# A change to a kernel

A Trainium2 kernel in Tile. Each change is traced through the code before it is run; then its result is given, and at the end why.

## The inputs

The reference program's inputs, by name, type and shape:

~~~text
x: float32 [4, 64, 256, 256]
L0_conv_c1_w: float32 [64, 64, 3, 3]
L0_conv_c1_b: float32 [64]
L0_conv_c2_w: float32 [128, 64]
L0_conv_c2_b: float32 [128]
L0_conv_sh_w: float32 [64, 1, 1, 3]
L0_conv_sh_b: float32 [64]
L0_conv_sv_w: float32 [64, 1, 3, 1]
L0_conv_sv_b: float32 [64]
L0_conv_gate_w: float32 [3, 64]
L0_conv_e0_w1: float32 [2, 64]
L0_conv_e0_b1: float32 [2]
L0_conv_e0_w2: float32 [2, 64]
L0_conv_e0_b2: float32 [2]
L0_conv_e0_w3: float32 [64, 2]
L0_conv_e0_b3: float32 [64]
L0_conv_e1_w1: float32 [4, 64]
L0_conv_e1_b1: float32 [4]
L0_conv_e1_w2: float32 [4, 64]
L0_conv_e1_b2: float32 [4]
L0_conv_e1_w3: float32 [64, 4]
L0_conv_e1_b3: float32 [64]
L0_conv_e2_w1: float32 [8, 64]
L0_conv_e2_b1: float32 [8]
L0_conv_e2_w2: float32 [8, 64]
L0_conv_e2_b2: float32 [8]
L0_conv_e2_w3: float32 [64, 8]
L0_conv_e2_b3: float32 [64]
L0_conv_proj_w: float32 [64, 64]
L0_conv_proj_b: float32 [64]
L1_conv_w1: float32 [64, 64, 3, 3]
L1_conv_b1: float32 [64]
L1_conv_gamma1: float32 [64]
L1_conv_beta1: float32 [64]
L1_conv_w2: float32 [64, 64, 3, 3]
L1_conv_b2: float32 [64]
L1_conv_gamma2: float32 [64]
L1_conv_beta2: float32 [64]
~~~

## The kernel

This version passes the check below.

~~~python
from collections import defaultdict
from contextlib import ExitStack
from itertools import zip_longest
import concourse.bass as bass
import concourse.tile as tile
from concourse import bass_isa, mybir
from concourse._compat import with_exitstack
F32 = mybir.dt.float32
F32R = mybir.dt.float32r
AF = mybir.ActivationFunctionType
ALU = mybir.AluOpType
AX = mybir.AxisListType
PSUM = bass.MemoryType.PSUM
DRAM = bass.MemoryType.DRAM
B, C, H, W = 4, 64, 256, 256
P = 128
NPAIR = H // 2
NSKEW = NPAIR + 1
PW = W + 2
GP = 2
GF = GP * W
NG = NPAIR // GP
NOCT = NG // 2
CG = 4
CPAIR = CG * GP
NCH = NG // CG
LOWS = (2, 4, 8)
NLOW = sum(LOWS)
GN_EPS = 1e-5
BN_EPS = 1e-5
KEEP = 14
QMAX = 127.0
ROUND = 12582912.0
@with_exitstack
def conv_preact_kernel(ctx: ExitStack, tc: tile.TileContext, io, col128, colset, col64):
    nc = tc.nc
    x_s = io["x"].rearrange("b c (two r) w -> b (c two) (r w)", two=2)
    out_v = io["out"].rearrange("b c (r two) w -> b two c r w", two=2)
    const = ctx.enter_context(tc.tile_pool(name="const", bufs=1))
    stat = ctx.enter_context(tc.tile_pool(name="stat", bufs=2))
    ring = ctx.enter_context(tc.tile_pool(name="ring", bufs=3))
    psum = ctx.enter_context(tc.tile_pool(name="psum", bufs=1, space=PSUM))
    dram = ctx.enter_context(tc.tile_pool(name="dram", bufs=1, space=DRAM))
    BANKS = {"c": 2, "a": 2, "p": 2, "k": 2}
    def bank(tag, name):
        return psum.tile([P, GP, W], F32, tag=tag, name=name, bufs=BANKS[tag])
    t1_d = [dram.tile([P, NPAIR, W], F32, name=f"t1_d{b}") for b in range(B)]
    y_d = [dram.tile([P, NPAIR, W], F32, name=f"y_d{b}") for b in range(B)]
    y_v = [t.rearrange("(par c) (q half) w -> half par c q w", par=2, half=2) for t in y_d]
    h1_d = [dram.tile([P, NSKEW, W], F32, name=f"h1_d{b}") for b in range(B)]
    h2_d = [dram.tile([P, NPAIR, W], F32, name=f"h2_d{b}") for b in range(B)]
    def flat(t):
        return t.rearrange("p a b -> p (a b)")
    def chunk_in(name):
        return ring.tile([P, CPAIR + 3, PW], F32, tag="in", name=name)
    def dense_in(name, n):
        return flat(chunk_in(name))[:, 0 : n * W].rearrange("p (a b) -> p a b", b=W)
    layers = ExitStack()
    def split_tiles(pool, name):
        tiles = [
            [pool.tile([P, CPAIR + 1, PW], F32R, name=f"half_{name}{i}{j}", bufs=1) for j in range(2)]
            for i in range(2)
        ]
        for t in (*tiles[0], *tiles[1]):
            nc.gpsimd.memset(t.bitcast(F32)[:, :, 0 : PW : PW - 1], 0.0)
        return tiles
    halves = split_tiles(layers.enter_context(tc.tile_pool(name="halves1", bufs=1)), "1")
    work = layers.enter_context(tc.tile_pool(name="work", bufs=2))
    def chunk_out(name, tag, bufs):
        return work.tile([P, CPAIR, W], F32, tag=tag, name=name, bufs=bufs)
    low = work.tile([P, NG // 4, GF], F32, name="low", bufs=1)
    plan = defaultdict(list)
    def at(step, order, call, *args):
        plan[step, order].append((call, args))
    eps = const.tile([P, 1], F32, name="eps")
    nc.vector.memset(eps, GN_EPS)
    eps_bn = const.tile([P, 1], F32, name="eps_bn")
    nc.vector.memset(eps_bn, BN_EPS)
    ones = const.tile([P, P], F32, name="ones")
    nc.vector.memset(ones, 1.0)
    zeros = const.tile([P, PW], F32, name="zeros")
    nc.vector.memset(zeros, 0.0)
    m128 = const.tile([P, io["m128"].shape[1]], F32, name="m128")
    def c128(name):
        return m128[:, col128[name][0] : col128[name][1]]
    def conv_weights(w):
        return w.rearrange("p (k m o) -> p k m o", k=3, m=2)
    def column(name, n=1):
        return const.tile([P, n], F32, name=name)
    av = const.tile([P, 3, C], F32, name="av")
    sv_sum, sh_sum, sh_bias, tap_bias = (column(n) for n in ("sv_sum", "sh_sum", "sh_bias", "tap_bias"))
    end, ends = column("end", 2), column("ends", 2)
    outer = const.tile([P, 2, W], F32, name="outer")
    wk = const.tile([P, 2, 2, 32], F32, name="wk")
    both = const.tile([P, P], F32, name="both")
    k_bias = column("k_bias")
    pw3 = const.tile([P, C], F32, name="pw3")
    pb3 = column("pb3", 3)
    wq = {n: const.tile([P, 6 * P], F32R, name=f"{n}_q") for n in ("w1", "w2")}
    w_scale = {n: column(f"scale_{n}") for n in ("w1", "w2")}
    sh = c128("sh")
    def weights():
        mset_t = chunk_out("mset", "o", 3)
        mset = flat(mset_t)[:, 0 : io["mset"].shape[1]]
        nc.sync.dma_start(mset, io["mset"])
        m64_t = chunk_out("m64", "o", 3)
        m64 = flat(m64_t)[0:C, 0 : io["m64"].shape[1]]
        nc.sync.dma_start(m64, io["m64"])
        def cset(name):
            return mset[:, colset[name][0] : colset[name][1]]
        def c64(name):
            return m64[:, col64[name][0] : col64[name][1]]
        nc.vector.tensor_tensor(flat(av), cset("c2_a"), cset("sv"), ALU.mult)
        nc.vector.tensor_reduce(sv_sum, c128("sv"), AX.X, ALU.add)
        nc.vector.tensor_reduce(sh_sum, sh, AX.X, ALU.add)
        nc.vector.tensor_scalar(sh_bias, sh_sum, c128("c2_ba"), c128("sh_b"), ALU.mult, ALU.add)
        nc.vector.tensor_scalar(tap_bias, sv_sum, sh_bias, c128("sv_b"), ALU.mult, ALU.add)
        for i in range(2):
            nc.vector.tensor_scalar(end[:, i : i + 1], sh[:, 2 * i : 2 * i + 1], c128("c2_ba"), None, ALU.mult)
        nc.vector.tensor_scalar(ends, end, sv_sum, None, ALU.mult)
        for i in range(2):
            o = outer[:, i, :]
            nc.vector.tensor_scalar(o, zeros[:, 0:W], sh_bias, None, ALU.add)
            nc.vector.tensor_tensor(o[:, 0 : W : W - 1], o[:, 0 : W : W - 1], end, ALU.subtract)
            nc.vector.tensor_scalar(o, o, c128("sv")[:, 2 * i : 2 * i + 1], None, ALU.mult)
        nc.vector.memset(wk, 0.0)
        ps = bank("k", "ps_wk")
        nc.tensor.matmul(ps[:, 0, 0:NLOW], c64("c2_k"), c64("w2_t")[:, 0:NLOW], start=True, stop=True)
        for s in range(2):
            half = slice(s * C, s * C + C)
            for i in range(2):
                o = 16 * (i ^ s)
                nc.vector.tensor_copy(wk[half, s, i, o : o + NLOW], ps[half, 0, 0:NLOW])
        nc.vector.memset(both, 0.0)
        ps = bank("p", "ps_kb")
        nc.tensor.matmul(ps[:, 0, 0:1], c64("w2_t"), c64("c2_bk"), start=True, stop=True)
        nc.vector.tensor_tensor(k_bias, ps[:, 0, 0:1], c128("e_b2"), ALU.add)
        ps = bank("k", "ps_pw3")
        nc.tensor.matmul(ps[:, 0, 0:C], c64("w3"), c64("proj_t")[:, 0:C], start=True, stop=True)
        nc.vector.tensor_copy(pw3, ps[:, 0, 0:C])
        ps = bank("p", "ps_pb3")
        nc.tensor.matmul(ps[:, 0, 0:3], c64("proj_t"), c64("b3"), start=True, stop=True)
        nc.vector.tensor_copy(pb3, ps[:, 0, 0:3])
        for name in ("w1", "w2"):
            w = cset(name)
            top = stat.tile([P, 1], F32, tag="s1", name=f"top_{name}")
            nc.vector.tensor_reduce(top, w, AX.X, ALU.max, apply_absolute_value=True)
            top_all = stat.tile([P, 1], F32, tag="s2", name=f"top_all_{name}")
            nc.gpsimd.partition_all_reduce(top_all, top, P, bass_isa.ReduceOp.max)
            scale = w_scale[name]
            nc.vector.tensor_scalar(scale, top_all, 1.0 / QMAX, None, ALU.mult)
            inv = stat.tile([P, 1], F32, tag="s3", name=f"inv_{name}")
            nc.vector.reciprocal(inv, scale)
            nc.vector.tensor_scalar(w, w, inv, ROUND, ALU.mult, ALU.add)
            nc.vector.tensor_scalar(w, w, ROUND, None, ALU.subtract)
            nc.vector.tensor_scalar(wq[name], w, QMAX, -QMAX, ALU.min, ALU.max)
    def combine(mv, n, avg, eps_t, out, name):
        mean = out[:, 0:1]
        ps = bank("k", f"ps_m_{name}")
        nc.tensor.matmul(ps[:, 0, 0:n], avg, mv[:, :, 0], start=True, stop=True)
        nc.vector.tensor_reduce(mean, ps[:, 0, 0:n], AX.X, ALU.add)
        nc.vector.tensor_scalar(mean, mean, 1.0 / n, None, ALU.mult)
        d = stat.tile([P, n], F32, tag="cd", name=f"d_{name}")
        nc.vector.tensor_scalar(d, mv[:, :, 0], mean, None, ALU.subtract)
        nc.vector.tensor_tensor(d, d, d, ALU.mult)
        nc.vector.tensor_tensor(d, d, mv[:, :, 1], ALU.add)
        yield
        ps = bank("p", f"ps_v_{name}")
        nc.tensor.matmul(ps[:, 0, 0:n], avg, d, start=True, stop=True)
        var = stat.tile([P, 1], F32, tag="cv", name=f"var_{name}")
        nc.vector.tensor_reduce(var, ps[:, 0, 0:n], AX.X, ALU.add)
        nc.scalar.activation(var, var, AF.Sqrt, bias=eps_t, scale=1.0 / n)
        nc.vector.reciprocal(out[:, 1:2], var)
    def group_norm(st, avg, out, name):
        mv = stat.tile([P, 1, 2], F32, tag="mv", name=f"mv_{name}")
        nc.vector.bn_aggr(mv[:, 0, :], flat(st))
        yield
        yield from combine(mv, 1, avg, eps, out, name)
    def convolve(ps, w, tiles, i, n, matrices=(0, 1)):
        w = conv_weights(w)
        terms = [(kx, m, t) for m in matrices for kx in range(3) for t in tiles]
        for j, (kx, m, t) in enumerate(terms):
            nc.tensor.matmul(
                ps[:, 0:n, :],
                w[:, kx, m, :],
                t[:, i + m : i + m + n, kx : kx + W],
                start=(j == 0),
                stop=(j == len(terms) - 1),
            )
    def prepare(halves, y, k, a=0, e=CPAIR + 1, do=("upper", "lower")):
        upper, lower = (t[:, a:e, 1 : 1 + W] for t in halves[k % 2])
        if "upper" in do:
            nc.scalar.activation(upper, y[:, a:e, :], AF.Copy)
        if "lower" in do:
            nc.vector.tensor_tensor(lower, y[:, a:e, :], upper.bitcast(F32), ALU.subtract)
    gn1, gn2, c1s, c1_bias = {}, {}, {}, {}
    bn1 = const.tile([P, B, 2], F32, name="bn1")
    bn2 = const.tile([P, B, 2], F32, name="bn2")
    st_x, x_in = {}, {}
    def stats_load(b, k, tag, bufs):
        x_in[b, k] = chunk_out(f"xs_in_{b}_{k}", tag, bufs)
        nc.sync.dma_start(flat(x_in[b, k]), x_s[b][:, k * CPAIR * W : (k + 1) * CPAIR * W])
    def stats_group(b, g):
        if g == 0:
            st_x[b] = stat.tile([P, NG, 6], F32, tag="st_x", name=f"st_x{b}")
        t = x_in[b, g // CG]
        i = g % CG * GP
        nc.vector.bn_stats(st_x[b][:, g, :], t[:, i : i + GP, :])
    def stats_end(b):
        own = stat.tile([P, 2], F32, tag="gx", name=f"gx_{b}")
        yield from group_norm(st_x.pop(b), c128("avgx"), own, f"x{b}")
        yield
        gn1[b] = stat.tile([P, 2], F32, tag="gn1", name=f"gn1_{b}")
        ps = bank("k", f"ps_gx_{b}")
        nc.tensor.matmul(ps[:, 0, 0:2], c128("from_x"), own, start=True, stop=True)
        nc.vector.tensor_copy(gn1[b], ps[:, 0, 0:2])
        c1s[b] = stat.tile([P, 3, 3, C], F32, tag="c1s", name=f"c1s_{b}")
        nc.vector.tensor_scalar(
            c1s[b].rearrange("p a b c -> p (a b c)"), c128("c1"), gn1[b][:, 1:2], None, ALU.mult
        )
        for half in (slice(0, C), slice(C, P)):
            nc.vector.tensor_reduce(both[half, half], c1s[b][half].rearrange("p a b c -> p c (a b)"), AX.X, ALU.add)
        yield
        ps = bank("p", f"ps_cb_{b}")
        nc.tensor.matmul(ps[:, 0, 0:1], both, gn1[b][:, 0:1], start=True, stop=True)
        c1_bias[b] = stat.tile([P, 1], F32, tag="c1b", name=f"c1b_{b}")
        nc.vector.tensor_tensor(c1_bias[b], c128("c1_b"), ps[:, 0, 0:1], ALU.subtract)
    xs_of, hs, xss, k_sb, pooled, open_c, open_a = {}, {}, {}, {}, {}, {}, {}
    finished = mybir.DependencyInfo(mybir.DependencyClass.Sync, mybir.DependencyReason.DATA)
    tick = column("tick")
    last, ticked = [], []
    def divide():
        ins = nc.gpsimd.memset(tick, 0.0)
        tc.add_manual_dep(ins.ins, last[0].ins.name, finished, reason="bank change")
        ticked[:] = [ins]
    def quarter(ps, out_half, in_half, w, rhs, at_out, **flags):
        o, i = (slice(h * C, h * C + C) for h in (out_half, in_half))
        ins = nc.tensor.matmul(ps[o, at_out[0] : at_out[1], :], w[i], rhs[i], **flags)
        if ticked:
            tc.add_manual_dep(ins.ins, ticked.pop().ins.name, finished, reason="bank change")
        last[:] = [ins]
    def rounds(*lists):
        for calls in zip_longest(*lists):
            for call in calls:
                if call:
                    quarter(*call[0], **call[1])
    def front_alloc(b, k):
        xs_of[b, k] = chunk_in(f"x_{b}_{k}")
    def front_load(b, k):
        x = xs_of[b, k]
        for half, slot, first, n in ((0, 2, 0, CG + 1), (0, 3, 1, CG), (1, 0, -1, CG + 1), (1, 3, 2, CG)):
            row = 2 * k * CPAIR + first
            if row < 0:
                row, slot, n = row + 4, slot + 2, n - 1
            n = min(n, (H - 1 - row) // 4 + 1)
            nc.sync.dma_start(
                x[half * C : half * C + C, slot : slot + 2 * n - 1 : 2, 1 : 1 + W],
                io["x"][b][:, row : row + 4 * n - 3 : 4, :],
            )
    def front_pad(b, k):
        x, mean = xs_of[b, k], gn1[b][:, 0:1]
        edges = zeros[:, 0 : 2 * CPAIR + 6].rearrange("p (a b) -> p a b", b=2)
        nc.gpsimd.tensor_scalar(x[:, :, 0 : PW : PW - 1], edges, mean, None, ALU.add)
        if k == 0:
            nc.gpsimd.tensor_scalar(x[C:P, 0, :], zeros[C:P], mean[C:P], None, ALU.add)
        if k == NCH - 1:
            nc.gpsimd.tensor_scalar(x[0:C, CPAIR + 2, :], zeros[0:C], mean[0:C], None, ALU.add)
    def conv_tile(b, n, t, in_half, first, last):
        ps, x = open_c[n, t], xs_of[b, n // 2]
        i = 4 * (n % 2) + 2
        terms = {
            (0, 0): ([(1, i), (2, i + 1)], [(0, i), (1, i + 1)]),
            (0, 1): ([(0, i - 2)], [(2, i + 1)]),
            (1, 0): ([(0, i + 1)], [(2, i + 2)]),
            (1, 1): ([(1, i + 1), (2, i)], [(0, i + 1), (1, i)]),
        }[t, in_half]
        lists = []
        for out_half in range(2):
            calls = [(ky, kx, slot) for ky, slot in terms[out_half] for kx in range(3)]
            lists.append(
                [
                    (
                        (ps, out_half, in_half, c1s[b][:, ky, kx, :], x[:, slot : slot + 3 : 2, kx : kx + W], (0, GP)),
                        dict(start=(first and i == 0), stop=(last and i == len(calls) - 1)),
                    )
                    for i, (ky, kx, slot) in enumerate(calls)
                ]
            )
        return lists
    def front_conv_a(b, n):
        if n == 0:
            pooled[b] = stat.tile([P, NG], F32, tag="pooled", name=f"pooled_{b}")
        for t in range(2):
            open_c[n, t] = bank("c", f"ps_c_{b}_{n}_{t}")
        rounds(*conv_tile(b, n, 0, 0, True, False), *conv_tile(b, n, 1, 1, True, False))
    def front_conv_b(b, n):
        rounds(*conv_tile(b, n, 1, 0, False, True), *conv_tile(b, n, 0, 1, False, True))
        for t in range(2):
            h = hs[b, n, t] = work.tile([P, GP, W], F32, tag=f"h{t}", name=f"h_{b}_{n}_{t}", bufs=5)
            nc.scalar.activation(flat(h), flat(open_c.pop((n, t))), AF.Gelu, bias=c1_bias[b])
    def taps_lists(b, n, slot, in_half, first, last):
        ps = open_a[n, slot]
        own = [(hs[b, n, t], (0, GP), 0) for t in range(2)]
        above = [(hs[b, n - 1, 1], (0, 1), 1)] if n > 0 else []
        above += [(hs[b, n, 1], (1, 2), 0)]
        below = [(hs[b, n, 0], (0, 1), 1)]
        below += [(hs[b, n + 1, 0], (1, 2), 0)] if n < NOCT - 1 else []
        terms = {
            (0, 0): ([(1, [own[0]])], [(1, [own[1]])]),
            (0, 1): ([(2, [own[0]]), (0, above)], [(0, [own[0]]), (2, [own[1]])]),
            (1, 0): ([(0, [own[1]]), (2, below)], [(0, [own[0]]), (2, [own[1]])]),
            (1, 1): ([(1, [own[1]])], [(1, [own[0]])]),
        }[slot, in_half]
        lists = []
        for out_half in range(2):
            calls = [(tap, *piece) for tap, pieces in terms[out_half] for piece in pieces]
            lists.append(
                [
                    (
                        (ps, out_half, in_half, av[:, tap, :], h[:, q : q + to[1] - to[0], :], to),
                        dict(start=(first and i == 0), stop=(last and i == len(calls) - 1)),
                    )
                    for i, (tap, h, to, q) in enumerate(calls)
                ]
            )
        return lists
    def front_taps_a(b, n):
        for slot in range(2):
            open_a[n, slot] = bank("a", f"ps_a_{b}_{n}_{slot}")
        rounds(*taps_lists(b, n, 1, 0, True, False), *taps_lists(b, n, 0, 1, True, False))
    def front_taps_b(b, n):
        rounds(*taps_lists(b, n, 0, 0, False, True), *taps_lists(b, n, 1, 1, False, True))
        for slot in range(2):
            ps = open_a.pop((n, slot))
            t = work.tile([P, GP, W], F32, tag="t", name=f"t_{b}_{n}_{slot}")
            nc.scalar.activation(flat(t), flat(ps), AF.Identity, bias=tap_bias, scale=sh[:, 1:2])
            nc.vector.scalar_tensor_tensor(
                t[:, :, 1:W], ps[:, :, 0 : W - 1], sh[:, 0:1], t[:, :, 1:W], ALU.mult, ALU.add
            )
            nc.vector.scalar_tensor_tensor(
                t[:, :, 0 : W - 1], ps[:, :, 1:W], sh[:, 2:3], t[:, :, 0 : W - 1], ALU.mult, ALU.add
            )
            nc.vector.tensor_tensor(
                t[:, :, 0 : W : W - 1],
                t[:, :, 0 : W : W - 1],
                ends.unsqueeze(1).to_broadcast([P, GP, 2]),
                ALU.subtract,
            )
            if (n, slot) in ((0, 0), (NOCT - 1, 1)):
                edge = t[0:C, slot, :]
                nc.vector.tensor_tensor(edge, edge, outer[0:C, slot, :], ALU.subtract)
            g = 2 * n + slot
            xss[b, g] = work.tile([P, GF], F32, tag="xs", name=f"xs_{b}_{g}", bufs=6)
            nc.scalar.activation(xss[b, g], flat(t), AF.Gelu, accum_out=pooled[b][:, g : g + 1])
    def front_k(b, j):
        ps = bank("k", f"ps_k_{b}_{j}")
        for t in range(2):
            for q in range(4):
                nc.tensor.matmul(
                    flat(ps)[32 * q : 32 * q + 32],
                    wk[:, q % 2, t, :],
                    flat(hs[b, 2 * j + q // 2, t]),
                    start=(t == 0),
                    stop=(t == 1),
                )
        k_sb[b, j] = work.tile([P, GF], F32, tag="k", name=f"k_{b}_{j}")
        nc.scalar.activation(k_sb[b, j], flat(ps), AF.Identity, bias=k_bias)
    def front_proj(b, n):
        pss = [bank("p", f"ps_p_{b}_{n}_{slot}") for slot in range(2)]
        proj = c128("proj")
        rounds(
            *(
                [((pss[i], i ^ s, i, proj, xss[b, 2 * n + s].rearrange("p (a b) -> p a b", b=W), (0, GP)), dict(start=True, stop=True))]
                for i in range(2)
                for s in range(2)
            )
        )
        k, i = n // 2, 4 * (n % 2) + 2
        for slot in range(2):
            t1 = xs_of[b, k][:, i + slot : i + slot + 3 : 2, 1 : 1 + W]
            nc.vector.tensor_tensor(t1, pss[slot], t1, ALU.add)
        if n % 2 == 1:
            nc.sync.dma_start(t1_d[b][:, k * CPAIR : (k + 1) * CPAIR, :], xs_of[b, k][:, 2 : CPAIR + 2, 1 : 1 + W])
    def front_q(b, j):
        ps = bank("k", f"ps_q_{b}_{j}")
        for q in range(4):
            nc.tensor.matmul(
                flat(ps)[32 * q : 32 * q + 32], c128("e_w1"), xss.pop((b, 4 * j + q)), start=True, stop=True
            )
        nc.vector.scalar_tensor_tensor(low[:, j, :], flat(ps), c128("e_b1"), k_sb.pop((b, j)), ALU.add, ALU.mult)
    wm, out_bias, ys, st_y = {}, {}, {}, {}
    def gate(b):
        psum_t = stat.tile([P, 1], F32, tag="s1", name=f"psum_{b}")
        nc.vector.tensor_reduce(psum_t, pooled.pop(b), AX.X, ALU.add)
        spread = stat.tile([P, P], F32, tag="spread", name=f"spread_{b}", bufs=1)
        nc.vector.tensor_scalar(spread, ones, psum_t, 1.0 / (H * W), ALU.mult, ALU.mult)
        yield
        ps = bank("k", f"ps_g_{b}")
        nc.tensor.matmul(ps[:, 0, 0:3], spread, c128("gate"), start=True, stop=True)
        lg = stat.tile([P, 3], F32, tag="lg", name=f"lg_{b}")
        nc.vector.tensor_copy(lg, ps[:, 0, 0:3])
        mx = stat.tile([P, 1], F32, tag="s2", name=f"mx_{b}")
        nc.vector.tensor_reduce(mx, lg, AX.X, ALU.max)
        nc.vector.tensor_scalar(lg, lg, mx, None, ALU.subtract)
        g = stat.tile([P, 3], F32, tag="gate", name=f"gate_{b}")
        nc.scalar.activation(g, lg, AF.Exp)
        tot = stat.tile([P, 1], F32, tag="s3", name=f"tot_{b}")
        nc.vector.tensor_reduce(tot, g, AX.X, ALU.add)
        nc.vector.reciprocal(tot, tot)
        nc.vector.tensor_scalar(g, g, tot, None, ALU.mult)
        keep = stat.tile([P, 3], F32, tag="keep", name=f"keep_{b}")
        beat = stat.tile([P, 2], F32, tag="beat", name=f"beat_{b}")
        for e in range(3):
            for n, o in enumerate(j for j in range(3) if j != e):
                nc.vector.tensor_tensor(
                    beat[:, n : n + 1], g[:, o : o + 1], g[:, e : e + 1], ALU.is_ge if o < e else ALU.is_gt
                )
            nc.vector.tensor_tensor(keep[:, e : e + 1], beat[:, 0:1], beat[:, 1:2], ALU.mult)
        nc.vector.tensor_scalar(keep, keep, -1.0, 1.0, ALU.mult, ALU.add)
        nc.vector.tensor_tensor(g, g, keep, ALU.mult)
        wm[b] = stat.tile([P, 4, C], F32, tag="wm", name=f"wm_{b}")
        for i in range(4):
            pick = stat.tile([P, 3], F32, tag="pick", name=f"pick_{b}_{i}")
            nc.vector.tensor_tensor(pick, g, c128(f"of_{i}"), ALU.mult)
            row = stat.tile([P, 1], F32, tag="row", name=f"row_{b}_{i}")
            nc.vector.tensor_reduce(row, pick, AX.X, ALU.add)
            nc.vector.tensor_scalar(wm[b][:, i, :], pw3, row, None, ALU.mult)
        pick = stat.tile([P, 3], F32, tag="pick", name=f"pick_{b}_b")
        nc.vector.tensor_tensor(pick, g, pb3, ALU.mult)
        out_bias[b] = stat.tile([P, 1], F32, tag="ob", name=f"ob_{b}")
        nc.vector.tensor_reduce(out_bias[b], pick, AX.X, ALU.add)
        nc.vector.tensor_tensor(out_bias[b], out_bias[b], c128("proj_b"), ALU.add)
    def out_load(b, k):
        ys[b, k] = chunk_out(f"y_{b}_{k}", "o", 3)
        nc.sync.dma_start(ys[b, k], t1_d[b][:, k * CPAIR : (k + 1) * CPAIR, :])
    def out_groups(b, j):
        if j == 0:
            st_y[b] = stat.tile([P, NG, 6], F32, tag="st_y", name=f"st_y{b}")
        k, slot = j // 2, j % 2
        pss = []
        for i in range(2):
            ps = bank("p", f"ps_o_{b}_{j}_{i}")
            rows = slice(i * C, i * C + C)
            w = wm[b][rows, 2 * slot : 2 * slot + 2, :]
            nc.tensor.matmul(flat(ps), flat(w), low[rows, k, :], start=True, stop=True)
            pss.append(ps)
        for i, ps in enumerate(pss):
            g = 2 * j + i
            y = ys[b, k][:, 4 * i + slot : 4 * i + slot + 3 : 2, :]
            nc.vector.scalar_tensor_tensor(y, ps, out_bias[b], y, ALU.add, ALU.add)
            nc.vector.bn_stats(st_y[b][:, g, :], y)
            if g % CG == CG - 1:
                y = ys.pop((b, k))
                for half in range(2):
                    for slot in range(2):
                        nc.sync.dma_start(
                            y_v[b][half, slot ^ half][:, k * CG : (k + 1) * CG],
                            y[half * C : half * C + C, slot : CPAIR - 1 + slot : 2],
                        )
    def out_end(b):
        gn2[b] = const.tile([P, 3], F32, name=f"gn2_{b}")
        yield from group_norm(st_y.pop(b), c128("avg4"), gn2[b][:, 0:2], f"y{b}")
        nc.vector.tensor_scalar(gn2[b][:, 2:3], gn2[b][:, 0:1], gn2[b][:, 1:2], -1.0, ALU.mult, ALU.mult)
    y_in, h_out, st_h = {}, {}, {}
    def conv1_load(b, k):
        y = y_in[b, k] = dense_in(f"yn_{b}_{k}", CPAIR + 1)
        a = 1 if k == 0 else 0
        nc.sync.dma_start(y[:, a : CPAIR + 1, :], y_d[b][:, k * CPAIR + a - 1 : (k + 1) * CPAIR, :])
    def conv1_prepare(b, k):
        y = y_in[b, k]
        a = 1 if k == 0 else 0
        if k == 0:
            nc.gpsimd.memset(y[:, 0, :], 0.0)
        nc.scalar.activation(y[:, a:, :], y[:, a:, :], AF.Identity, bias=gn2[b][:, 2:3], scale=gn2[b][:, 1:2])
        prepare(halves, y, k, do=("upper",))
    def conv1_lower(b, k):
        prepare(halves, y_in.pop((b, k)), k, do=("lower",))
    def conv1(b, s):
        if s == 0:
            st_h[b] = stat.tile([P, NG + 1, 6], F32, tag="st_h", name=f"st_h{b}")
        k, i = s // CG, s % CG * GP
        st = st_h[b]
        ps = bank("ca"[s % 2], f"ps_h_{b}_{s}")
        if s < NG:
            if i == 0:
                h_out[b] = chunk_out(f"h1_{b}_{k}", "s", 2)
            h = h_out[b][:, i : i + GP, :]
            convolve(ps, wq["w1"], halves[k % 2], i, GP)
            nc.scalar.activation(h, ps, AF.Identity, bias=c128("b1"), scale=w_scale["w1"])
            if s == 0:
                nc.vector.bn_stats(st[0:C, NG, :], h[0:C, 0, :])
                nc.vector.bn_stats(st[:, 0, :], h[:, 1, :])
            else:
                nc.vector.bn_stats(st[:, s, :], h)
            if s % CG == CG - 1:
                nc.scalar.dma_start(h1_d[b][:, k * CPAIR : (k + 1) * CPAIR, :], h_out.pop(b))
        else:
            h = stat.tile([P, 1, W], F32, tag="h_end", name=f"h_end_{b}")
            convolve(ps, wq["w1"], halves[(NCH - 1) % 2], CPAIR, 1, (0,))
            nc.scalar.activation(h, ps[:, 0:1, :], AF.Identity, bias=c128("b1"), scale=w_scale["w1"])
            nc.vector.bn_stats(st[C:P, NG, :], h[C:P, 0, :])
            nc.scalar.dma_start(h1_d[b][:, NPAIR:NSKEW, :], h)
            nc.vector.bn_aggr(bn1[:, b, :], flat(st_h.pop(b)))
    for k in range(NCH):
        stats_load(0, k, *(("s", 2), ("o", 3))[k % 2])
        if k == 0:
            nc.sync.dma_start(m128, io["m128"])
        for g in range(k * CG, (k + 1) * CG):
            stats_group(0, g)
    for k in range(2):
        front_alloc(0, k)
        front_load(0, k)
    weights()
    for _ in stats_end(0):
        pass
    for k in range(2):
        front_pad(0, k)
    def at_each(places, chain):
        for place in places:
            at(*place, next, chain, None)
    F_STEPS = NOCT
    CONV1 = B * F_STEPS
    def plan_front(b):
        t = b * F_STEPS
        for k in range(NCH):
            if b > 0 or k >= 2:
                at(t + 2 * k - 1, 0, front_alloc, b, k)
                at(t + 2 * k - 1, 0, front_pad, b, k)
                at(t + 2 * k - 1, 0, front_load, b, k)
        for n in range(NOCT):
            at(t + n, 2, front_conv_a, b, n)
            at(t + n, 3, divide)
            at(t + n, 5, front_conv_b, b, n)
            at(t + n + 2, 6, front_taps_a, b, n)
            at(t + n + 2, 7, divide)
            at(t + n + 2, 9, front_taps_b, b, n)
            at(t + n + 3, 4, front_proj, b, n)
        for j in range(NG // 4):
            at(t + 2 * j + 3, 4, front_k, b, j)
            at(t + 2 * j + 4, 8, front_q, b, j)
        at_each(((t + NOCT + 2, 5), (t + NOCT + 2, 8)), gate(b))
    def plan_stats(b, t, per):
        for k in range(NCH):
            at(t + int((k - 1) * CG / per), 11, stats_load, b, k, "s", 2)
        for g in range(NG):
            at(t + int(g / per), 10, stats_group, b, g)
        e = t + int(NG / per) + 1
        at_each(((e, 10), (e + 1, 4), (e + 1, 8), (e + 2, 4), (e + 2, 8)), stats_end(b))
    def plan_out(b, t, per, order):
        for k in range(NCH):
            at(max(t + int((k - 1.5) * 2 / per) - 1, t - 2), 5, out_load, b, k)
        for j in range(NG // 2):
            at(t + int(j / per), order, out_groups, b, j)
        e = t + int(NG / 2 / per) + 1
        at_each(((e, 10), (e + 1, 4), (e + 1, 8)), out_end(b))
    def plan_conv1(b):
        t = CONV1 + b * (NG + 1)
        for k in range(NCH):
            at(CONV1 - 1 + 2 * k if b == 0 and k < 3 else t + 4 * k - 9, 0, conv1_load, b, k)
            at(t + (-1, 2)[k] if b == 0 and k < 2 else t + 4 * k - 4, 1, conv1_prepare, b, k)
            at(t + (-1, 2)[k] if b == 0 and k < 2 else t + 4 * k - 4, 10, conv1_lower, b, k)
        for s in range(NG + 1):
            at(t + s, 2, conv1, b, s)
    for b in range(B):
        plan_front(b)
        if b < B - 1:
            plan_stats(b + 1, b * F_STEPS + 1, 2.5)
        plan_out(b, (b + 1) * F_STEPS + 3, 1 if b < B - 1 else 0.25, 7)
        plan_conv1(b)
    with tc.manual_schedule(
        engines={mybir.EngineType.PE, mybir.EngineType.SP, mybir.EngineType.DVE, mybir.EngineType.Pool}
    ):
        for key in sorted(plan):
            for call, args in plan[key]:
                call(*args)
    def bn_affine(mv, gamma, beta, out, name):
        ms = stat.tile([P, 2], F32, tag="ms", name=f"ms_{name}")
        for _ in combine(mv, B, c128("avg2"), eps_bn, ms, name):
            pass
        nc.vector.tensor_tensor(out[:, 0:1], ms[:, 1:2], c128(gamma), ALU.mult)
        t = stat.tile([P, 1], F32, tag="s1", name=f"t_{name}")
        nc.vector.tensor_tensor(t, ms[:, 0:1], out[:, 0:1], ALU.mult)
        nc.vector.tensor_tensor(out[:, 1:2], c128(beta), t, ALU.subtract)
    h_in = {}
    chunks = [(b, k) for b in range(B) for k in range(NCH)]
    def conv2_load(i):
        b, k = chunks[i]
        h = h_in[i] = dense_in(f"h_{b}_{k}", CPAIR + 1)
        nc.sync.dma_start(h, h1_d[b][:, k * CPAIR : (k + 1) * CPAIR + 1, :])
    def conv2_prepare(i):
        b, k = chunks[i]
        h = h_in.pop(i)
        cuts = (0, GP + 1, CPAIR + 1) if i == 0 else (0, CPAIR + 1)
        for a, e in zip(cuts, cuts[1:]):
            nc.scalar.activation(h[:, a:e, :], h[:, a:e, :], AF.Relu, bias=ss1[:, 1:2], scale=ss1[:, 0:1])
            if k == 0 and a == 0:
                nc.gpsimd.memset(h[C:P, 0, :], 0.0)
            if k == NCH - 1:
                nc.gpsimd.memset(h[0:C, CPAIR, :], 0.0)
            prepare(halves2, h, k, a, e)
    for i in range(2):
        conv2_load(i)
    ss1 = const.tile([P, 2], F32, name="ss1")
    bn_affine(bn1, "g1", "be1", ss1, "bn1")
    layers.close()
    kept = ctx.enter_context(tc.tile_pool(name="kept", bufs=1, reuse_waits="tile"))
    halves_pool = ExitStack()
    halves2 = split_tiles(
        halves_pool.enter_context(tc.tile_pool(name="halves2", bufs=1, reuse_waits="tile")), "2"
    )
    conv2_prepare(0)
    h2 = {}
    def chunk_h2(b, k):
        h2[b, k] = kept.tile([P, CPAIR, W], F32, tag="h2", name=f"h2_{b}_{k}", bufs=KEEP)
        return h2[b, k]
    for i, (b, k) in enumerate(chunks):
        if k == 0:
            st = stat.tile([P, NG, 6], F32, tag="st_h", name=f"st_h2_{b}")
        h = chunk_h2(b, k)
        for n in range(CG):
            if n == 0 and i + 2 < len(chunks):
                conv2_load(i + 2)
            if n == 0 and i + 1 < len(chunks):
                conv2_prepare(i + 1)
            ps = bank("ca"[n % 2], f"ps_h2_{b}_{k}_{n}")
            convolve(ps, wq["w2"], halves2[k % 2], n * GP, GP)
            o = h[:, n * GP : (n + 1) * GP, :]
            nc.scalar.activation(o, ps, AF.Identity, bias=c128("b2"), scale=w_scale["w2"])
            nc.vector.bn_stats(st[:, k * CG + n, :], o)
        if i < len(chunks) - KEEP:
            nc.scalar.dma_start(h2_d[b][:, k * CPAIR : (k + 1) * CPAIR, :], h)
            del h2[b, k]
        if k == NCH - 1:
            nc.vector.bn_aggr(bn2[:, b, :], flat(st))
    steps = chunks[-KEEP:] + chunks[:-KEEP]
    shift = const.tile([P, B], F32, name="shift")
    ss2 = const.tile([P, 2], F32, name="ss2")
    y_of = {}
    halves_pool.close()
    end = ctx.enter_context(tc.tile_pool(name="end", bufs=2, reuse_waits="tile"))
    AHEAD = 4
    def end_load(i):
        b, k = steps[i]
        if i % 5 < 3:
            y_of[i] = dense_in(f"y_end_{b}_{k}", CPAIR)
        else:
            y_of[i] = end.tile([P, CPAIR, W], F32, tag="y", name=f"y_end_{b}_{k}")
        nc.sync.dma_start(y_of[i], y_d[b][:, k * CPAIR : (k + 1) * CPAIR, :])
    for i in range(AHEAD):
        end_load(i)
    bn_affine(bn2, "g2", "be2", ss2, "bn2")
    for b in range(B):
        nc.vector.tensor_scalar(shift[:, b : b + 1], gn2[b][:, 2:3], ss2[:, 1:2], None, ALU.add)
    for i, (b, k) in enumerate(steps):
        if i + AHEAD < len(steps):
            end_load(i + AHEAD)
        y, h = y_of.pop(i), h2.pop((b, k))
        v = end.tile([P, CPAIR, W], F32, tag="v", name=f"v_{b}_{k}")
        nc.scalar.activation(v, y, AF.Identity, bias=shift[:, b : b + 1], scale=gn2[b][:, 1:2])
        nc.vector.scalar_tensor_tensor(h, h, ss2[:, 0:1], v, ALU.mult, ALU.add)
        nc.vector.scalar_tensor_tensor(h, h, 0.0, y, ALU.max, ALU.add)
        for par in range(2):
            nc.sync.dma_start(out_v[b, par][:, k * CPAIR : (k + 1) * CPAIR, :], h[par * C : (par + 1) * C])
        j = i - 3 + KEEP
        if i >= 3 and j < len(steps):
            b2, k2 = steps[j]
            nc.sync.dma_start(chunk_h2(b2, k2), h2_d[b2][:, k2 * CPAIR : (k2 + 1) * CPAIR, :])
def _packed(parts, rows):
    import numpy as np
    at, cols, n = {}, [], 0
    for name, a in parts.items():
        a = np.asarray(a).reshape(rows, -1)
        at[name] = (n, n + a.shape[1])
        cols.append(a)
        n += a.shape[1]
    return np.ascontiguousarray(np.concatenate(cols, axis=1)), at
def _layout(a):
    import numpy as np
    f = np.float32
    def pair(t, taps):
        z = np.zeros_like(t[..., 0, :])
        return np.concatenate(
            [np.stack([z if k is None else t[..., k, :] for k in outs], -2) for outs in taps]
        )
    N = None
    TO_SKEWED = (((N, 0), (0, 1)), ((1, 2), (2, N)))
    TO_ALIGNED = (((1, 0), (0, N)), ((N, 2), (2, 1)))
    def conv(w, how):
        t = w.transpose(1, 3, 2, 0)
        return np.stack([pair(t, taps) for taps in how], 2)
    def twice(v):
        return np.concatenate([v, v])
    def diagonal(m):
        z = np.zeros_like(m)
        return np.concatenate([np.concatenate([m, z], 1), np.concatenate([z, m], 1)])
    def rank_rows(v):
        v = np.concatenate([v, np.zeros((16 - NLOW, v.shape[1]), f)])
        return np.tile(v, (8, 1))
    e = [{k: np.asarray(a[f"L0_conv_e{i}_{k}"]) for k in ("w1", "b1", "w2", "b2", "w3", "b3")} for i in range(3)]
    l0 = {k[8:]: np.asarray(v) for k, v in a.items() if k.startswith("L0_conv_")}
    l1 = {k[8:]: np.asarray(v) for k, v in a.items() if k.startswith("L1_conv_")}
    w1, w2 = (np.concatenate([x[k] for x in e]) for k in ("w1", "w2"))
    w3 = np.concatenate([x["w3"] for x in e], axis=1)
    low_b1, low_b2 = (np.concatenate([x[k] for x in e])[:, None] for k in ("b1", "b2"))
    sv = l0["sv_w"].reshape(C, 3)
    c2_a = l0["c2_w"][:C].T
    expert = np.repeat(np.arange(3), LOWS)
    of = np.zeros((4, 2, 2, 2, 16, 3), f)
    for i, (group, half) in enumerate(((0, 0), (1, 0), (1, 1), (0, 1))):
        of[i, :, group, half, np.arange(NLOW), expert] = 1.0
    chan = np.arange(P) % C
    m128 = {
        "c1": twice(l0["c1_w"].transpose(1, 2, 3, 0)),
        "e_w1": diagonal(np.concatenate([w1.T, np.zeros((C, 16 - NLOW), f)], 1)),
        "proj": twice(l0["proj_w"].T),
        "avg4": (chan[:, None] // 2 == chan[None] // 2).astype(f) / 4,
        "avg2": (chan[:, None] == chan[None]).astype(f) / 2,
        "avgx": (np.arange(P)[:, None] // 4 == np.arange(P)[None] // 4).astype(f) / 4,
        "from_x": (np.arange(P)[:, None] == 2 * chan[None]).astype(f),
        "gate": twice(l0["gate_w"].T),
        **{f"of_{i}": of[i] for i in range(4)},
        "sh": twice(l0["sh_w"].reshape(C, 3)),
        "sv": twice(sv),
        "e_b1": rank_rows(low_b1), "e_b2": rank_rows(low_b2),
        "c1_b": twice(l0["c1_b"]), "c2_ba": twice(l0["c2_b"][:C]), "sh_b": twice(l0["sh_b"]),
        "sv_b": twice(l0["sv_b"]), "proj_b": twice(l0["proj_b"]),
        "b1": twice(l1["b1"]), "g1": twice(l1["gamma1"]), "be1": twice(l1["beta1"]),
        "b2": twice(l1["b2"]), "g2": twice(l1["gamma2"]), "be2": twice(l1["beta2"]),
    }
    mset = {
        "w1": conv(l1["w1"], TO_SKEWED), "w2": conv(l1["w2"], TO_ALIGNED),
        "c2_a": twice(np.stack([c2_a] * 3, 1)), "sv": twice(np.stack([sv.T] * C)),
    }
    m64 = {
        "c2_k": np.tile(l0["c2_w"][C:], (1, 2)),
        "c2_bk": l0["c2_b"][C:],
        "w2_t": rank_rows(w2).T,
        "w3": rank_rows(w3.T).T,
        "proj_t": np.tile(l0["proj_w"].T, (1, 2)),
        "b3": np.stack([x["b3"] for x in e], 1),
    }
    return _packed(m128, P), _packed(mset, P), _packed(m64, C)
def kernel(**inputs):
    import numpy as _np
    import concourse.bacc as _bacc
    from concourse.bass_utils import run_bass_kernel_spmd as _run
    (m128, col128), (mset, colset), (m64, col64) = _layout(inputs)
    arrays = {"x": _np.ascontiguousarray(inputs["x"]), "m128": m128, "mset": mset, "m64": m64}
    nc = _bacc.Bacc("TRN2", target_bir_lowering=False, num_devices=1, dynamic_dma_scratch_size=1024)
    io = {n: nc.dram_tensor(f"in_{n}", a.shape, F32, kind="ExternalInput").ap() for n, a in arrays.items()}
    io["out"] = nc.dram_tensor("out_0", (B, C, H, W), F32, kind="ExternalOutput").ap()
    with tile.TileContext(nc) as tc:
        conv_preact_kernel(tc, io, col128, colset, col64)
    r = _run(nc, [{f"in_{n}": a for n, a in arrays.items()}], core_ids=[0])
    return r.results[0]["out_0"]
~~~

## The check

Each version is built for the chip and then run in the instruction-level simulator with its race detector on. The run must end, and the outputs must be finite and agree with the reference within bounds. A version can fail by a data race, a semaphore race, a deadlock, NaN or inf, wrong values, a read of memory that it has not written, or a refusal by the build. The simulator fills memory that was never written with NaN and refuses most reads of bytes that still belong to an earlier tile. Tile gives a tile its slot at its first write; tiles of one tag take their slots in the order in which the code first writes them, while other ready work may be reordered; a deadlock over slots is found when the kernel is built. The race detector takes semaphore waits and drains, with what follows from them, as order. Queue order serves between TensorE's matmuls and transposes, except in the row-tile case below; on another engine it does not order a compute instruction's write after an earlier compute instruction's read, whatever the distance. It also counts as data races, when nothing orders them, two engines on one PSUM bank and 32-partition quadrant, reads included; two matmuls from different row tiles of one tiling mode into one bank and quadrant; and two Pool instructions in which different Q7 cores both read or both write the same 16 partitions, the cores being counted from each operand's start partition. A wait on an engine's compute instruction covers its earlier compute instructions. Most reads of SBUF or PSUM bytes last written under another tensor's name are refused, padding included.

## Change 1, to the kernel above

~~~diff
--- before.py
+++ after.py
@@ -57,14 +57,14 @@
         return flat(chunk_in(name))[:, 0 : n * W].rearrange("p (a b) -> p a b", b=W)
     layers = ExitStack()
     def split_tiles(pool, name):
-        tiles = [
-            [pool.tile([P, CPAIR + 1, PW], F32R, name=f"half_{name}{i}{j}", bufs=1) for j in range(2)]
-            for i in range(2)
-        ]
-        for t in (*tiles[0], *tiles[1]):
+        tiles = []
+        for i in range(2):
+            t = pool.tile([P, 2 * (CPAIR + 1), PW], F32R, tag="half", name=f"half_{name}{i}", bufs=2)
             nc.gpsimd.memset(t.bitcast(F32)[:, :, 0 : PW : PW - 1], 0.0)
+            tiles.append([t[:, j * (CPAIR + 1) : (j + 1) * (CPAIR + 1), :] for j in range(2)])
         return tiles
-    halves = split_tiles(layers.enter_context(tc.tile_pool(name="halves1", bufs=1)), "1")
+    halves1_pool = layers.enter_context(tc.tile_pool(name="halves1", bufs=1))
+    halves = []
     work = layers.enter_context(tc.tile_pool(name="work", bufs=2))
     def chunk_out(name, tag, bufs):
         return work.tile([P, CPAIR, W], F32, tag=tag, name=name, bufs=bufs)
@@ -235,17 +235,21 @@
         ticked[:] = [ins]
     def quarter(ps, out_half, in_half, w, rhs, at_out, **flags):
         o, i = (slice(h * C, h * C + C) for h in (out_half, in_half))
-        ins = nc.tensor.matmul(ps[o, at_out[0] : at_out[1], :], w[i], rhs[i], **flags)
-        if ticked:
-            tc.add_manual_dep(ins.ins, ticked.pop().ins.name, finished, reason="bank change")
-        last[:] = [ins]
-    def rounds(*lists):
+        last[:] = [nc.tensor.matmul(ps[o, at_out[0] : at_out[1], :], w[i], rhs[i], **flags)]
+    def rounds(*lists, divided=False):
         for calls in zip_longest(*lists):
             for call in calls:
                 if call:
                     quarter(*call[0], **call[1])
+                    if divided and ticked:
+                        tc.add_manual_dep(last[0].ins, ticked.pop().ins.name, finished, reason="bank change")
     def front_alloc(b, k):
-        xs_of[b, k] = chunk_in(f"x_{b}_{k}")
+        c = b * NCH + k
+        if c % 5 < 3 or c >= B * NCH - 3:
+            xs_of[b, k] = chunk_in(f"x_{b}_{k}")
+        else:
+            t = halves1_pool.tile([P, 2 * (CPAIR + 1), PW], F32, tag="half", name=f"x_{b}_{k}", bufs=2)
+            xs_of[b, k] = t[:, 0 : CPAIR + 3, :]
     def front_load(b, k):
         x = xs_of[b, k]
         for half, slot, first, n in ((0, 2, 0, CG + 1), (0, 3, 1, CG), (1, 0, -1, CG + 1), (1, 3, 2, CG)):
@@ -294,7 +298,7 @@
             open_c[n, t] = bank("c", f"ps_c_{b}_{n}_{t}")
         rounds(*conv_tile(b, n, 0, 0, True, False), *conv_tile(b, n, 1, 1, True, False))
     def front_conv_b(b, n):
-        rounds(*conv_tile(b, n, 1, 0, False, True), *conv_tile(b, n, 0, 1, False, True))
+        rounds(*conv_tile(b, n, 1, 0, False, True), *conv_tile(b, n, 0, 1, False, True), divided=True)
         for t in range(2):
             h = hs[b, n, t] = work.tile([P, GP, W], F32, tag=f"h{t}", name=f"h_{b}_{n}_{t}", bufs=5)
             nc.scalar.activation(flat(h), flat(open_c.pop((n, t))), AF.Gelu, bias=c1_bias[b])
@@ -329,7 +333,7 @@
             open_a[n, slot] = bank("a", f"ps_a_{b}_{n}_{slot}")
         rounds(*taps_lists(b, n, 1, 0, True, False), *taps_lists(b, n, 0, 1, True, False))
     def front_taps_b(b, n):
-        rounds(*taps_lists(b, n, 0, 0, False, True), *taps_lists(b, n, 1, 1, False, True))
+        rounds(*taps_lists(b, n, 0, 0, False, True), *taps_lists(b, n, 1, 1, False, True), divided=True)
         for slot in range(2):
             ps = open_a.pop((n, slot))
             t = work.tile([P, GP, W], F32, tag="t", name=f"t_{b}_{n}_{slot}")
@@ -397,6 +401,7 @@
         yield
         ps = bank("k", f"ps_g_{b}")
         nc.tensor.matmul(ps[:, 0, 0:3], spread, c128("gate"), start=True, stop=True)
+        yield
         lg = stat.tile([P, 3], F32, tag="lg", name=f"lg_{b}")
         nc.vector.tensor_copy(lg, ps[:, 0, 0:3])
         mx = stat.tile([P, 1], F32, tag="s2", name=f"mx_{b}")
@@ -404,6 +409,7 @@
         nc.vector.tensor_scalar(lg, lg, mx, None, ALU.subtract)
         g = stat.tile([P, 3], F32, tag="gate", name=f"gate_{b}")
         nc.scalar.activation(g, lg, AF.Exp)
+        yield
         tot = stat.tile([P, 1], F32, tag="s3", name=f"tot_{b}")
         nc.vector.tensor_reduce(tot, g, AX.X, ALU.add)
         nc.vector.reciprocal(tot, tot)
@@ -463,24 +469,35 @@
         nc.vector.tensor_scalar(gn2[b][:, 2:3], gn2[b][:, 0:1], gn2[b][:, 1:2], -1.0, ALU.mult, ALU.mult)
     y_in, h_out, st_h = {}, {}, {}
     def conv1_load(b, k):
-        y = y_in[b, k] = dense_in(f"yn_{b}_{k}", CPAIR + 1)
+        if b == 0 and k == 0:
+            y = y_in[b, k] = chunk_out(f"yn_{b}_{k}", "s", 2)
+        else:
+            y = y_in[b, k] = dense_in(f"yn_{b}_{k}", CPAIR + 1)
         a = 1 if k == 0 else 0
-        nc.sync.dma_start(y[:, a : CPAIR + 1, :], y_d[b][:, k * CPAIR + a - 1 : (k + 1) * CPAIR, :])
+        at_y = y[:, y.shape[1] - CPAIR - 1 + a :, :]
+        nc.sync.dma_start(at_y, y_d[b][:, k * CPAIR + a - 1 : (k + 1) * CPAIR, :])
     def conv1_prepare(b, k):
         y = y_in[b, k]
         a = 1 if k == 0 else 0
+        at_y = y[:, y.shape[1] - CPAIR - 1 + a :, :]
+        nc.scalar.activation(at_y, at_y, AF.Identity, bias=gn2[b][:, 2:3], scale=gn2[b][:, 1:2])
+        upper, lower = (t[:, :, 1 : 1 + W] for t in halves[k % 2])
         if k == 0:
-            nc.gpsimd.memset(y[:, 0, :], 0.0)
-        nc.scalar.activation(y[:, a:, :], y[:, a:, :], AF.Identity, bias=gn2[b][:, 2:3], scale=gn2[b][:, 1:2])
-        prepare(halves, y, k, do=("upper",))
+            for t in (upper, lower):
+                nc.gpsimd.memset(t.bitcast(F32)[:, 0, :], 0.0)
+        nc.scalar.activation(upper[:, a:, :], at_y, AF.Copy)
     def conv1_lower(b, k):
-        prepare(halves, y_in.pop((b, k)), k, do=("lower",))
+        y = y_in.pop((b, k))
+        a = 1 if k == 0 else 0
+        at_y = y[:, y.shape[1] - CPAIR - 1 + a :, :]
+        upper, lower = (t[:, a:, 1 : 1 + W] for t in halves[k % 2])
+        nc.vector.tensor_tensor(lower, at_y, upper.bitcast(F32), ALU.subtract)
     def conv1(b, s):
         if s == 0:
             st_h[b] = stat.tile([P, NG + 1, 6], F32, tag="st_h", name=f"st_h{b}")
         k, i = s // CG, s % CG * GP
         st = st_h[b]
-        ps = bank("ca"[s % 2], f"ps_h_{b}_{s}")
+        ps = bank("c" if b == 0 and s < 10 else "ca"[s % 2], f"ps_h_{b}_{s}")
         if s < NG:
             if i == 0:
                 h_out[b] = chunk_out(f"h1_{b}_{k}", "s", 2)
@@ -520,25 +537,30 @@
             at(*place, next, chain, None)
     F_STEPS = NOCT
     CONV1 = B * F_STEPS
+    def tail(step):
+        return step if step < CONV1 else CONV1 + 4 * (step - CONV1)
     def plan_front(b):
         t = b * F_STEPS
         for k in range(NCH):
             if b > 0 or k >= 2:
-                at(t + 2 * k - 1, 0, front_alloc, b, k)
-                at(t + 2 * k - 1, 0, front_pad, b, k)
-                at(t + 2 * k - 1, 0, front_load, b, k)
+                early = 1 if (b, k) == (B - 1, NCH - 1) else 2
+                for call in (front_alloc, front_pad, front_load):
+                    at(t + 2 * k - early, 0, call, b, k)
         for n in range(NOCT):
             at(t + n, 2, front_conv_a, b, n)
-            at(t + n, 3, divide)
-            at(t + n, 5, front_conv_b, b, n)
-            at(t + n + 2, 6, front_taps_a, b, n)
-            at(t + n + 2, 7, divide)
-            at(t + n + 2, 9, front_taps_b, b, n)
-            at(t + n + 3, 4, front_proj, b, n)
+            place = t + n + 2 if b < B - 1 else tail(t + n + 2)
+            at(place, 3, front_taps_a, b, n)
+            at(t + n, 4, divide)
+            if place >= CONV1:
+                at(place, 4, divide)
+            at(t + n, 6, front_conv_b, b, n)
+            at(place, 7, front_taps_b, b, n)
+            at(t + n + 3 if b < B - 1 else tail(t + n + 3), 5, front_proj, b, n)
         for j in range(NG // 4):
-            at(t + 2 * j + 3, 4, front_k, b, j)
-            at(t + 2 * j + 4, 8, front_q, b, j)
-        at_each(((t + NOCT + 2, 5), (t + NOCT + 2, 8)), gate(b))
+            at(t + 2 * j + 3 if b < B - 1 else tail(t + 2 * j + 3), 9, front_k, b, j)
+            at(t + 2 * j + 4 if b < B - 1 else tail(t + 2 * j + 4), 9, front_q, b, j)
+        e = t + NOCT + 2 if b < B - 1 else tail(t + NOCT + 2)
+        at_each(((e, 1), (e, 5), (e, 10), (e, 12)), gate(b))
     def plan_stats(b, t, per):
         for k in range(NCH):
             at(t + int((k - 1) * CG / per), 11, stats_load, b, k, "s", 2)
@@ -555,17 +577,24 @@
         at_each(((e, 10), (e + 1, 4), (e + 1, 8)), out_end(b))
     def plan_conv1(b):
         t = CONV1 + b * (NG + 1)
+        if b == 0:
+            at(t - 3, 0, lambda: halves.extend(split_tiles(halves1_pool, "1")))
         for k in range(NCH):
-            at(CONV1 - 1 + 2 * k if b == 0 and k < 3 else t + 4 * k - 9, 0, conv1_load, b, k)
-            at(t + (-1, 2)[k] if b == 0 and k < 2 else t + 4 * k - 4, 1, conv1_prepare, b, k)
-            at(t + (-1, 2)[k] if b == 0 and k < 2 else t + 4 * k - 4, 10, conv1_lower, b, k)
+            if b == 0 and k < 3:
+                load, ready = ((t - 3, t - 1), (t - 1, t + 1), (t + 2, t + 5))[k]
+            else:
+                load, ready = t + 4 * k - 9, t + 4 * k - 4
+            at(load, 0, conv1_load, b, k)
+            at(ready, 1, conv1_prepare, b, k)
+            at(ready, 10, conv1_lower, b, k)
         for s in range(NG + 1):
             at(t + s, 2, conv1, b, s)
     for b in range(B):
         plan_front(b)
         if b < B - 1:
             plan_stats(b + 1, b * F_STEPS + 1, 2.5)
-        plan_out(b, (b + 1) * F_STEPS + 3, 1 if b < B - 1 else 0.25, 7)
+        last_one = b == B - 1
+        plan_out(b, CONV1 + 12 if last_one else (b + 1) * F_STEPS + 3, 0.25 if last_one else 1, 8)
         plan_conv1(b)
     with tc.manual_schedule(
         engines={mybir.EngineType.PE, mybir.EngineType.SP, mybir.EngineType.DVE, mybir.EngineType.Pool}
~~~

### Trace

**1. Hunks in order.**
- `split_tiles`: two `[P, 18, PW]` F32R tiles, tag "half", bufs 2, replace four 9-row tiles; `halves` starts empty.
- `quarter`/`rounds`: the tick is consumed only with `divided=True`.
- `front_alloc`: some x chunks go to tag "half" as F32.
- `front_conv_b`, `front_taps_b`: pass `divided=True`.
- `gate`: two more yields.
- `conv1_load/prepare/lower`: chunk (0,0) uses tag "s"; row 0 is zeroed in the halves.
- `conv1`: banks "c" only for b=0, s<10.
- Plan: `tail`, new orders 1 to 12, one divide per step, x chunks loaded earlier, last `plan_out` at CONV1+12.

Constants: NG=64, NOCT=32, NCH=16, CONV1=128.

**2. Space and shape of the half tag.** Old: 4 × 9·258·4 = 4 × 9288 B. New: 2 × 18576 B, the same 37152 B. An x tile uses rows 0:11 of 18, and `edges` has 2·8+6 = 22 columns for 11 rows. The halves slice at rows 0:9 and 9:18. Closed.

**3. Does x rotation starve over five buffers?** Chunk c is allocated at step 2c−2. Its last use is `front_proj` for n=2k+1, at t+2k+4 order 5, which also issues the t1 store. With c%5 choosing three ring and two half slots, chunk c+5 is allocated at 2c+8, after 2c+4. At the end, c=58 and 59 are the last half tiles (k=10, 11), stored at 120 and 122. Chunks 60 to 63 all use the ring. Chunk 63 has `early = 1`, so it is allocated at 125, and chunk 60 was stored at 124. Closed.

**4. Can the real halves take the slots?** `at(t - 3, 0, lambda: halves.extend(...))` runs at 125, after the store at 122. The first `halves[0]` use is `conv1_prepare(0,0)` at 127. Pad columns are memset under the new names and columns 1:257 are written by prepare/lower, so convolve reads no x bytes. Row 0 of k=0 is zeroed in both upper and lower by `nc.gpsimd.memset(t.bitcast(F32)[:, 0, :], 0.0)`, an SBUF memset, legal on Pool. Zero has the same bits in F32R, and later chunks rewrite row 0. Closed.

**5. conv1 input indices.** (0,0): y has 8 rows, a=1, start 8−8−1+1=0; the source is y_d rows 0:8 and the destination is upper rows 1:9. For (b>0, 0): 9 rows, start 1. For k>0: start 0, nine rows. Row 0 of a 9-row y is never read when a=1. Closed.

**6. Does the ring deadlock at conv1's start?** yn_0_1 loads at 127, after chunk 61's store at 126. yn_0_2 loads at 130, after chunk 62's store (n=29, tail(128)=128). yn_0_3 loads at 131, but chunk 63 lives until n=31's projection at tail(130)=136. If that load had to take chunk 63's slot, SP would wait on a store queued behind it. Slots come from a pool of free ones, and yn_0_1 is finished by `conv1_lower` at 129, so its slot serves. yn_0_4 (135) takes yn_0_2's slot (lower at 133); yn_0_5 (139) finds chunk 63's. This closes through the free slot, and is the tightest place so far.

**7. Tag "s".** The last stats chunks end near step 90. yn_0_0 takes a slot at 125 and ends at 127. h1 chunks start at 128, 132, 136 with two slots. Closed.

**8. Is the row-tile division intact?** `conv_a` puts row tile 0 in ps 0 and row tile 1 in ps 1; `conv_b` swaps them. Taps do likewise. One step is now conv_a (2), taps_a (3), divide (4), proj (5), conv_b (6), taps_b (7). The tick memset waits on the last taps_a matmul, which covers the earlier conv_a ones. Projection does not pop `ticked`, since `divided` is False; the first conv_b matmul does. taps_b finds `ticked` empty, but sits behind that waiting matmul on TensorE, and the Trainium skill states that matmuls start and complete in program order. Steps 0 and 1 have no taps, so the last matmul is conv_a's. Steps 128 and 132 have no conv_b; `if place >= CONV1` adds a divide that taps_b pops. Projection writes `pss[i]` only from in_half i, so each bank sees one row tile. No unordered pair remains.

**9. hs, xs and k buffers.** taps_a(n) at n+2 order 3 reads hs[n+1], written at n+1 order 6. hs[n] ends at n+3, with five slots. For xs: front_q(j) is now at 2j+4 order 9, after taps_b(2j+2) at order 7. Live then: four plus two, six of six. Do the next writes, at 2j+5, find room? front_q(j) has freed four by then, with proj(2j+1) earlier at 2j+4 order 5. Tail: taps n=30 at 128, n=31 at 132, proj n=31 at (136,5), pop at (136,9). Closed with no spare.

**10. low.** front_q(b+1, jj) writes at 32(b+1)+2jj+4 order 9. The last old read, out_groups(b, 2jj+1), is at the same step, order 8. For b=2, out_groups(31) is at 130, and front_q(3,15) at 136. The read comes first in code, so the WAR gets its semaphore.

**11. gate.** Three yields and four places match. pooled is complete at t+33 order 7, and gate starts at t+34 order 1. Its "k" bank is held from order 5 to 10; front_q(b,15) at order 9 takes the second bank, freed by DVE before gate's copy. front_k of the next batch falls on odd steps before step 128. wm is ready at order 12, before out_groups at t+35. For the last batch gate is at 136, out_groups at 140. Closed.

**12. Earlier front_pad.** For b+1, k=0 it runs at 32b+30. gn1[b+1] is produced by the fourth `next`, at e+2 = 32b+29 order 4. A margin of one step remains.

**13. PSUM and late stages.** conv1 s=0 to 9 (128 to 137) uses "c", free after conv n=31 at 127; taps n=31 leaves "a" at 132, and s=11 first uses "a" at 139. out_groups(3) runs 140 to 264, out_end at 269 and 270; conv1_load(3,0) is at 314. out_load(3,0) at 138 reads t1_d chunk 0, stored long before. Pool memsets for halves[0] at b=1 run at 189; conv1 last read halves[0] at 187.

**14. Weighing.** No fault was found. The riskiest new access is the ring load of yn_0_3 at 131 while chunk 63 is live, closed by `conv1_lower(0,1)` at 129 freeing a slot. Next is the single tick serving two bank pairs, closed by the divide placed after taps_a. If something breaks, a slot deadlock is likeliest. The forecast is a pass.

Verdict before the run: it passes the check (chance of passing: 85 in 100).

### Result

The version passed the check. It also gave the right result on a Trainium2 chip.

## Why change 1 passed

A near version failed with a data race:

~~~text
PsumBankConflict: PSUM bank conflict (core 0): PE WRITE(ps_c_0_0_1_320) and the earlier PE WRITE(ps_c_0_0_1_320) both use PSUM bank 5, partitions 0-31, and nothing orders them: the earlier instruction is PE instruction #31 and engine PE is only synchronized with PE instructions through #7. PSUM collision: two Tensor Engine matmuls from different row tiles (stationary operands at SBUF partitions 64 and 0, tiling mode 64x64) write the same PSUM bank quadrant (partitions 0-63 and 0-63) without ordering. The PE array runs different row tiles of one tiling mode concurrently; on trn2 this is NRT error 1004 (PSUM_COLLISION) at 4 or more fp32 columns per matmul and silently wrong sums at 1-2 columns [cut]
~~~

From that version to this one:

~~~diff
--- before.py
+++ after.py
@@ -551,5 +551,7 @@
             place = t + n + 2 if b < B - 1 else tail(t + n + 2)
             at(place, 3, front_taps_a, b, n)
-            at(place, 4, divide)
+            at(t + n, 4, divide)
+            if place >= CONV1:
+                at(place, 4, divide)
             at(t + n, 6, front_conv_b, b, n)
             at(place, 7, front_taps_b, b, n)
~~~

It could most easily have broken where a `bank("c", ...)` tile changes row tile. `front_conv_a` writes `ps_c_0_0_1` with weights from partitions 64-127 (`conv_tile(b, n, 1, 1, ...)`); `front_conv_b` continues in that bank from partitions 0-63 (`conv_tile(b, n, 1, 0, ...)`). Deciding rule: two matmuls from different row tiles of one tiling mode into one bank and quadrant need more than queue order. The message states it, and the Trainium skill's PSUM page gives the same collision.

`at(t + n, 4, divide)` keeps it right. The tick memset depends on the last matmul that `quarter` issued, and the first matmul of `front_conv_b` depends on the memset.

The near version had only `at(place, 4, divide)`. In batch 0 `place` is n + 2, so its first divide falls at step 2; steps 0 and 1 have convolutions and no divide. At step 0 `ticked` is empty. The message names exactly that tile, partitions 64 and 0, with PE synchronized only through #7. Later batches were covered by the previous batch's taps at n = 30 and 31.

The new pair covers steps 0 to 127 by `t + n`, and the two last taps at 128 and 132 by `if place >= CONV1`. The projection between divide and `front_conv_b` cannot take the tick, because only `divided=True` pops it.

The trace in hindsight. Step 8 decided it: it treats steps 0 and 1, which have no taps, and steps 128 and 132, which have no conv_b; the first two are exactly where the near version had no divide, and its message falls at step 0. Recounted: chunk 60 stored at 124 before chunk 63's allocation at 125; yn_0_3 loaded at 131 after `conv1_lower` at 129; six xs tiles live of six; gn1 at 32b+29 against `front_pad` at 32b+30.

Step 14's ranking of a slot deadlock as likeliest was a guess; the near run broke at the tick, ranked second. That the kernel was built settles the slot doubts of steps 3, 6, 7 and 9 for this build. The chip run gave the right result.

To carry over. When one barrier is made to serve two pipelined stages offset in time, list the steps where only one stage runs, at both ends, and check that every change of row tile of one tiling mode in a PSUM bank and quadrant still has a wait or an explicit drain.
